# A change to a kernel

A Trainium2 kernel in Tile. Each change is traced through the code before it is run; then its result is given, and at the end why.

## The inputs

From the reference program:

~~~python
kernel_name = 'mk_flamingo_gated_d4_seqx_r8_c6f1cf'
~~~

The reference program's inputs, by name, type and shape:

~~~text
x: float32 [4, 256, 128]
ctx_1024: float32 [4, 256, 128]
mask_BxSxS2_bk0: bool [4, 256, 256]
g_xattn: float32 [4]
g_ffn: float32 [4]
L0_xattn_Wq: float32 [128, 128]
L0_xattn_Wk: float32 [128, 128]
L0_xattn_Wv: float32 [128, 128]
L0_xattn_Wo: float32 [128, 128]
L0_ffn_W_Q: float32 [128, 128]
L0_ffn_W_K: float32 [128, 128]
L0_ffn_W_O: float32 [128, 128]
L0_ffn_W_inv: float32 [128, 128]
L0_ffn_V_fwd: float32 [8, 128, 64]
L0_ffn_W_fwd: float32 [8, 128, 64]
L0_ffn_U_fwd: float32 [8, 128, 64]
L0_ffn_b_fwd: float32 [8, 128]
L0_ffn_V_inv: float32 [8, 128, 64]
L0_ffn_W_inv_exp: float32 [8, 128, 64]
L0_ffn_U_inv: float32 [8, 128, 64]
L0_ffn_b_inv: float32 [8, 128]
L0_ffn_router_w1: float32 [128, 128]
L0_ffn_router_b1: float32 [128]
L0_ffn_router_w2: float32 [8, 128]
L0_ffn_router_b2: float32 [8]
L0_ffn_alpha_bi: float32 []
L0_ffn_expert_bias: float32 [8]
L1_xattn_Wq: float32 [1024, 128]
L1_xattn_Wkv: float32 [2048, 128]
L1_xattn_Wo: float32 [128, 1024]
L1_xattn_nbias: float32 [1]
L1_ffn_centroids: float32 [8, 128]
L1_ffn_gamma: float32 [8, 128]
L1_ffn_beta: float32 [8, 128]
L1_ffn_W1: float32 [8, 512, 128]
L1_ffn_b1: float32 [8, 512]
L1_ffn_W2: float32 [8, 128, 512]
L1_ffn_b2: float32 [8, 128]
L2_ffn_kernel: float32 [128, 128]
L2_ffn_bias: float32 [128]
L2_ffn_a: float32 [128, 16]
L2_ffn_b: float32 [16, 128]
L3_xattn_ln_l_w: float32 [128]
L3_xattn_ln_l_b: float32 [128]
L3_xattn_ln_c_w: float32 [128]
L3_xattn_ln_c_b: float32 [128]
L3_xattn_Wq: float32 [128, 1024]
L3_xattn_Wkv: float32 [128, 2048]
L3_xattn_Wo: float32 [1024, 128]
L3_xattn_bo: float32 [128]
L3_ffn_gate_w: float32 [8, 128]
L3_ffn_gate_k: float32 [8, 128, 512]
L3_ffn_up_k: float32 [8, 128, 512]
L3_ffn_down_k: float32 [8, 512, 128]
L3_ffn_sh_gate: float32 [128, 256]
L3_ffn_sh_up: float32 [128, 256]
L3_ffn_sh_down: float32 [256, 128]
~~~

## The kernel

This version passes the check below. Parts that the changes do not touch are left out, as marked.

~~~python
import math
from contextlib import ExitStack
import numpy as np
import concourse.bass as bass
import concourse.tile as tile
from concourse import bass_isa, mybir
from concourse._compat import with_exitstack
from concourse.masks import make_identity
F32 = mybir.dt.float32
U8 = mybir.dt.uint8
I32 = mybir.dt.int32
AF = mybir.ActivationFunctionType
ALU = mybir.AluOpType
AX = mybir.AxisListType
P = 128
B, S, D = 4, 256, 128
T = S // P
G = 2
GT = G * T
GN = G * S
H = 16
E = 8
# ... lines 23 to 27 left out
def flamingo_kernel(ctx: ExitStack, tc: tile.TileContext, a: dict, out: bass.AP):
    nc = tc.nc
    const = ctx.enter_context(tc.tile_pool(name="const", bufs=1))
    wts = ctx.enter_context(tc.tile_pool(name="wts", bufs=1))
    work = ctx.enter_context(tc.tile_pool(name="work", bufs=2))
    small = ctx.enter_context(tc.tile_pool(name="small", bufs=4))
    dram = ctx.enter_context(tc.tile_pool(name="dram", bufs=2, space=bass.MemoryType.DRAM))
    psum = ctx.enter_context(tc.tile_pool(name="psum", bufs=2, space=bass.MemoryType.PSUM))
    def ps_mm(shape, name):
        return psum.tile(shape, F32, tag="mm", name=name, bufs=6)
    def ps_out(shape, name):
        return psum.tile(shape, F32, tag="po", name=name, bufs=2)
    def ps_pair(name):
        return [ps_mm([P, 512], f"{name}_{i}") for i in range(2)]
    def feat(name):
        return work.tile([P, GN], F32, tag="feat", name=name, bufs=8)
    def big(shape, name):
        return work.tile(shape, F32, tag="big", name=name, bufs=4)
    copies = [0]
    def evac(dst, src):
        copies[0] += 1
        if copies[0] % 2:
            nc.vector.tensor_copy(dst, src)
        else:
            nc.scalar.copy(dst, src)
# ... lines 53 to 57 left out
    def load(name, shape, src, tag=None):
# ... lines 59 to 67 left out
    def load_wide(i, src, down=False):
        t = wide0[:, i, :]
        if down:
            t = t.rearrange("p (c d) -> p c d", c=4)
            src = src.rearrange("(c p) d -> p c d", p=P)
        nc.sync.dma_start(out=t, in_=src)
        return t
    ctxT = load("ctxT", [P, B * S], a["ctxT"])
# ... lines 76 to 86 left out
    ):
# ... lines 88 to 90 left out
        f0b.append(load(bb, [E, D], a[bb]))
# ... lines 92 to 96 left out
    ctx_tm = load("ctx_tm", [P, B, T, D], a["ctx"].rearrange("b (t p) d -> p b t d", p=P))
    maskT = wts.tile([P, B, T, S], U8, name="maskT")
    nc.sync.dma_start(out=maskT, in_=a["maskT"].rearrange("b (t p) q -> p b t q", p=P))
    nb1 = load("nb1", [P, 1], a["L1x_nbias"].partition_broadcast(P))
    wq1 = load("wq1", [P, 1024], a["L1x_WqT"], tag="xwq")
    wkv1 = load("wkv1", [P, 2048], a["L1x_WkvT"], tag="xwkv")
    wo1 = load("wo1", [P, 8, D], a["L1x_WoT"].rearrange("(c p) d -> p c d", p=P), tag="xwo")
# ... lines 104 to 110 left out
    lnlw = load("lnlw", [P, 1], a["L3x_ln_l_w"])
    lnlb = load("lnlb", [P, 1], a["L3x_ln_l_b"])
    lncw = load("lncw", [P, 1], a["L3x_ln_c_w"])
    lncb = load("lncb", [P, 1], a["L3x_ln_c_b"])
    bo3 = load("bo3", [1, D], a["L3x_bo"])
    gwT = load("gwT", [P, E], a["L3f_gate_wT"])
    shg = load("shg", [P, 256], a["L3f_sh_gate"])
    shu = load("shu", [P, 256], a["L3f_sh_up"])
    shd = load("shd", [P, 2, D], a["L3f_sh_down"].rearrange("(c p) d -> p c d", p=P))
    ident = const.tile([P, P], F32, name="ident")
    make_identity(nc, ident)
    tri = const.tile([P, S], F32, name="tri")
    nc.gpsimd.memset(tri, 1.0)
    nc.gpsimd.affine_select(
        out=tri, in_=tri, pattern=[[1, S]], compare_op=ALU.is_ge, fill=0.0, base=0, channel_multiplier=-1
# ... lines 126 to 131 stand in the diff
        out=below, in_=below, pattern=[[1, E], [-1, E]], compare_op=ALU.is_gt, fill=0.0, base=0, channel_multiplier=0
    )
    nth = const.tile([1, 16, E], F32, name="nth")
    nc.gpsimd.iota(nth, pattern=[[1, 16], [0, E]], base=0, channel_multiplier=0, allow_small_or_imprecise_dtypes=True)
    zero = const.tile([P, D], F32, name="zero")
    nc.gpsimd.memset(zero, 0.0)
    nval = const.tile([P, T], F32, name="nval")
    nc.gpsimd.iota(nval, pattern=[[P, T]], base=1, channel_multiplier=1, allow_small_or_imprecise_dtypes=True)
    neghalf = const.tile([P, T], F32, name="neghalf")
    nc.gpsimd.memset(neghalf, -0.5)
    ones = const.tile([1, P], F32, name="ones")
    nc.gpsimd.memset(ones, 1.0)
    nmx = []
    for i in range(2):
# ... lines 146 to 152 stand in the diff
    nc.vector.tensor_tensor(row8, row8, ident.rearrange("p (j e) -> p j e", j=4), ALU.mult)
    nc.vector.tensor_reduce(ones8, row8.rearrange("p j e -> p (j e)"), AX.X, ALU.add)
    def values8(name):
# ... lines 156 to 165 stand in the diff
    rn = const.tile([P, T], F32, name="rn")
    nc.vector.reciprocal(rn, nval)
    gn0 = const.tile([P, T], F32, name="gn0")
    nc.vector.tensor_scalar(gn0, rn, tg[:, 4:5], None, ALU.mult)
    rbias0 = const.tile([P, E], F32, name="rbias0")
    nc.vector.tensor_tensor(rbias0, rb0, eb0, ALU.add)
    wmax = const.tile([P, 1], F32, name="wmax")
    nc.vector.tensor_reduce(wmax, wk2, AX.X, ALU.max, apply_absolute_value=True)
    wall = const.tile([P, 1], F32, name="wall")
    nc.gpsimd.partition_all_reduce(wall, wmax, P, bass_isa.ReduceOp.max)
    wscale = const.tile([P, 1], F32, name="wscale")
    nc.vector.tensor_scalar(wscale, wall, 1.0 / 7.0, None, ALU.mult)
    rscale = const.tile([P, 1], F32, name="rscale")
    nc.vector.reciprocal(rscale, wscale)
    wq2 = const.tile([P, D], F32, name="wq2")
    nc.vector.tensor_scalar(wq2, wk2, rscale, ROUND, ALU.mult, ALU.add)
    nc.vector.tensor_scalar(wq2, wq2, ROUND, 7.0, ALU.subtract, ALU.min)
    nc.vector.tensor_scalar(wq2, wq2, -8.0, wscale, ALU.max, ALU.mult)
    def layernorm(src, dst, name):
        st = small.tile([P, T, 6], F32, tag="bnst", name=f"st_{name}")
        mv = small.tile([P, T, 2], F32, tag="bnmv", name=f"mv_{name}")
        for t in range(T):
            nc.vector.bn_stats(st[:, t, :], src[:, t, :])
            nc.vector.bn_aggr(mv[:, t, :], st[:, t, :])
        ve = small.tile([P, T], F32, tag="bnve", name=f"ve_{name}")
        nc.gpsimd.tensor_scalar(ve, mv[:, :, 1], EPS, None, ALU.add)
        rs = small.tile([P, T], F32, tag="bnrs", name=f"rs_{name}")
        nc.gpsimd.tensor_tensor(rs, ve, neghalf, ALU.pow)
        for t in range(T):
            o, i = dst(t), src[:, t, :]
            if len(o.shape) > 2:
# ... lines 197 to 203 stand in the diff
        pt = ps_mm([P, S], f"pt_{name}")
        for t in range(T):
            nc.tensor.transpose(pt[:, t * P : (t + 1) * P], src[:, t, :], ident)
        evac(dst, pt)
    def project(w, src, name):
        pp = ps_mm([P, GN], f"pp_{name}")
        nc.tensor.matmul(pp, lhsT=w, rhs=src, start=True, stop=True)
        o = feat(name)
        evac(o, pp)
        return o
    def heads8(dst, product, engine, name):
        for cp in range(2):
            pt = ps_mm([P, 2, S], f"h8_{name}_{cp}")
            for ci in range(2):
                product(pt[:, ci, :], 2 * cp + ci)
            engine(dst[:, 2 * cp : 2 * cp + 2, :], pt)
    def turned_heads(src):
        def product(out, c):
            for t in range(T):
                nc.tensor.transpose(out[:, t * P : (t + 1) * P], src[:, t, c].rearrange("p j e -> p (j e)"), ident)
        return product
    def attention8(batches, start, finish, layer):
        rows = [slice(32 * j, 32 * j + 32) for j in range(4)]
        class Batch:
            def __init__(self, b):
                self.b, self.name = b, f"a{layer}_{b}"
                self.qp, self.kp, self.va = start(b)
                self.oT = [feat(f"oTp_{self.name}_{n}").rearrange("p (c q) -> p c q", c=2) for n in range(2)]
                self.qm = [feat(f"qm_{self.name}_{n}").rearrange("p (c q) -> p c q", c=2) for n in range(2)]
            def scores(self, c):
                self.sc = [ps_mm([P, T, S], f"sc_{self.name}_{c}_{j}") for j in range(4)]
                for qt in range(T):
                    for j, r in enumerate(rows):
                        nc.tensor.matmul(
                            self.sc[j][:, qt, :],
                            lhsT=self.qp[r, c, qt * P : (qt + 1) * P],
                            rhs=self.kp[r, c, :],
                            start=True,
                            stop=True,
                        )
# ... lines 244 to 246 left out
            def less_max(self, c):
                pm = ps_out([P, S], f"pm_{self.name}_{c}")
                for t in range(T):
                    nc.tensor.transpose(
                        pm[:, t * P : (t + 1) * P], nmx[c % 2][:, t].rearrange("p j e -> p (j e)"), ident
                    )
                nc.vector.tensor_tensor(self.qm[c // 2][:, c % 2, :], pm, self.qp[:, c, :], ALU.add)
            def weights(self, c):
                st = [ps_mm([P, T, S], f"st_{self.name}_{c}_{j}") for j in range(4)]
                for kt in range(T):
                    for j, r in enumerate(rows):
                        nc.tensor.matmul(
                            st[j][:, kt, :],
                            lhsT=self.kp[r, c, kt * P : (kt + 1) * P],
# ... lines 261 to 265 left out
                for n in range(2):
                    pw = work.tile([P, 2, T, S], F32, tag="pr", name=f"pw_{self.name}_{c}_{n}", bufs=4)
                    for i in range(2):
                        nc.scalar.activation(pw[:, i], st[2 * n + i], AF.Exp, scale=SCALE8)
                    out.append(pw)
                return out
            def values(self, c, pw):
                if c % 2 == 0:
                    self.po = ps_out([P, 2, S], f"po_{self.name}_{c}")
                for kt in range(T):
                    for j, r in enumerate(rows):
                        nc.tensor.matmul(
                            self.po[r, c % 2, :],
                            lhsT=self.va[:, kt, 4 * c + j, :],
                            rhs=pw[j // 2][:, j % 2, kt, :],
                            start=(kt == 0),
                            stop=(kt == T - 1),
                        )
# ... lines 284 to 290 stand in the diff
                    for c in range(4):
                        nc.tensor.transpose(
                            pf[:, 4 * c : 4 * c + 4, :].rearrange("p h e -> p (h e)"),
                            self.oT[c // 2][:, c % 2, t * P : (t + 1) * P],
                            ident,
                        )
                    nc.vector.reciprocal(rs[:, t, :], pf[:, :, 8])
                    nc.vector.tensor_tensor(
                        o[:, t], pf[:, :, 0:8], rs[:, t, :].unsqueeze(2).to_broadcast([P, H, 8]), ALU.mult
                    )
                return o.rearrange("p t h e -> p t (h e)")
        def after(a, c, pw):
            a.values(c, pw)
            if c == 3:
                finish(a.b, a.divided())
        a = Batch(batches[0])
        a.scores(0)
        a.maxima(0)
        behind, following = None, None
        for n in range(4 * len(batches)):
            c = n % 4
            if c == 2 and n // 4 + 1 < len(batches):
                following = Batch(batches[n // 4 + 1])
            ahead = a if c < 3 else following
            if ahead:
                ahead.scores((c + 1) % 4)
            a.less_max(c)
            if ahead:
                ahead.maxima((c + 1) % 4)
            pw = a.weights(c)
            if behind:
                after(*behind)
            behind = (a, c, pw)
            if c == 3:
# ... lines 325 to 422 stand in the diff
        nc.vector.tensor_tensor(o, o, idx8, ALU.mult)
        first = small.tile([P, GT], F32, tag="first", name=f"first_{name}")
        nc.vector.tensor_reduce(first, o, AX.X, ALU.min)
        nc.vector.tensor_tensor(o, idx8, first.unsqueeze(2).to_broadcast([P, GT, E]), ALU.is_equal)
        return o
    def softmax8(lg, n, name):
        m = small.tile([P, n], F32, tag="smm", name=f"smm_{name}")
        nc.vector.tensor_reduce(m, lg, AX.X, ALU.max)
        nc.vector.tensor_tensor(lg, lg, m.unsqueeze(2).to_broadcast([P, n, E]), ALU.subtract)
        nc.scalar.activation(lg, lg, AF.Exp)
        s = small.tile([P, n], F32, tag="sms", name=f"sms_{name}")
        nc.vector.tensor_reduce(s, lg, AX.X, ALU.add)
        nc.vector.reciprocal(s, s)
        nc.vector.tensor_tensor(lg, lg, s.unsqueeze(2).to_broadcast([P, n, E]), ALU.mult)
    def down(h, w, n, name):
        py = ps_out([P, GT, D], f"py_{name}")
# ... lines 439 to 447 left out
    for layer, k in ((1, 1), (3, 2)):
        for g in range(B // G):
            t = dram.tile([blocks(k) * BLOCK, D], F32, tag=f"rows{layer}", name=f"rows_f{layer}_{g}")
            nc.sync.dma_start(
                out=t.rearrange("(j p) d -> p j d", p=P), in_=zero.unsqueeze(1).to_broadcast([P, blocks(k), D])
            )
            slots_of[f"f{layer}_{g}"] = t
    class Routed:
        def __init__(self, hots, src, name):
# ... lines 457 to 487 left out
            base = small.tile([P, GT, E], F32, tag="base", name=f"base_{name}", bufs=2)
# ... lines 489 to 523 left out
        def run(self, weights, width, up):
# ... lines 525 to 528 left out
            def down(j, h, w):
# ... lines 530 to 532 left out
                nc.scalar.copy(self.ys[:, j, :], py)
                if j % 4 == 3 or j == n - 1:
                    nc.sync.dma_start(out=bv[:, j // 4 * 4 : j + 1, :], in_=self.ys[:, j // 4 * 4 : j + 1, :])
            behind = None
            for j in range(n):
                pt = ps_mm([P, P], f"pt_{name}_{j}")
                nc.tensor.transpose(pt, self.xs[:, j, :], ident)
                h, w = up(self, j, pt, f"{name}_{j}")
                if behind:
                    down(*behind)
                behind = (j, h, w)
            down(*behind)
            out = []
            for i, si in enumerate(self.slots):
                y = feat(f"yg_{name}_{i}").rearrange("p (t d) -> p t d", t=GT)
# ... lines 548 to 551 left out
                out.append(y)
            return out
    def start0(b):
        cb = ctxT[:, b * S : (b + 1) * S]
        qk = big([P, 2, 4, S], f"qk0_{b}")
        qp, kp = qk[:, 0], qk[:, 1]
        def key_heads(out, c):
            nc.tensor.matmul(out, lhsT=wk0[:, c, :], rhs=cb, start=True, stop=True)
        heads8(kp, key_heads, lambda o, i: nc.scalar.activation(o, i, AF.Identity, bias=ones8), f"kp0_{b}")
        va = values8(f"a0_{b}")
        pv = ps_mm([P, T, H, 8], f"pv0_{b}")
        for t in range(T):
            nc.tensor.matmul(
                pv[:, t].rearrange("p h e -> p (h e)"), lhsT=cb[:, t * P : (t + 1) * P], rhs=wv0, start=True, stop=True
# ... lines 566 to 579 stand in the diff
            nc.tensor.matmul(pf[:, t, :], lhsT=oT[:, t * P : (t + 1) * P], rhs=wo0, start=True, stop=True)
        nc.vector.scalar_tensor_tensor(x[b], pf, tg[:, 0:1], x[b], ALU.mult, ALU.add)
    for _ in attention8(range(B), start0, finish0, 0):
        pass
    for g in range(B // G):
        xT = feat(f"f0x_{g}")
        cT = feat(f"f0c_{g}")
        pc = ps_out([P, GN], f"f0pc_{g}")
        for i in range(G):
            xn = normed(x[G * g + i], f"x0f_{g}_{i}")
            transposed(xT[:, i * S : (i + 1) * S], xn, f"f0_{g}_{i}")
            nc.tensor.matmul(pc[:, i * S : (i + 1) * S], lhsT=xn[:, 0, :], rhs=tri, start=True, stop=False)
            nc.tensor.matmul(
                pc[:, i * S + P : (i + 1) * S], lhsT=xn[:, 1, :], rhs=tri[:, 0:P], start=False, stop=True
            )
        evac(cT, pc)
        q0 = project(f0["L0f_WQT"], xT, f"f0q_{g}")
        k0 = project(f0["L0f_WKT"], cT, f"f0k_{g}")
        qs = [q0, project(f0["L0f_WinvT"], q0, f"f0iq_{g}")]
        ks = [k0, project(f0["L0f_WinvT"], k0, f"f0ik_{g}")]
        plg = ps_out([P, 2, GT, E], f"f0lg_{g}")
        for br in range(2):
            ph = ps_mm([P, GN], f"f0ph_{g}_{br}")
            nc.tensor.matmul(ph, lhsT=f0["L0f_w1T"], rhs=qs[br], start=True, stop=True)
            hT = feat(f"f0h_{g}_{br}")
            nc.scalar.activation(hT, ph, AF.Gelu, bias=b1c0)
# ... lines 606 to 609 left out
        lg = small.tile([P, 2 * GT, E], F32, tag="lg", name=f"f0w_{g}")
# ... lines 611 to 619 left out
        for br in range(2):
# ... lines 621 to 630 left out
            wb = big([P, 4, GN], f"f0wb_{g}_{br}")
# ... lines 632 to 634 left out
            wB.append(wb)
        po = ps_out([P, GN], f"f0po_{g}")
        for br in range(2):
            nc.tensor.matmul(po, lhsT=f0b[br], rhs=wT[br], start=(br == 0), stop=False)
        def products(br, c):
            cs = slice(c * P, (c + 1) * P)
            pp = ps_pair(f"f0pp_{g}_{br}_{c}")
            nc.tensor.matmul(pp[0], lhsT=f0v[br][:, cs], rhs=qs[br], start=True, stop=True)
            nc.tensor.matmul(pp[1], lhsT=f0w[br][:, cs], rhs=ks[br], start=True, stop=True)
            pr = work.tile([P, 2, 512], F32, tag="pr", name=f"f0pr_{g}_{br}_{c}", bufs=4)
            nc.scalar.copy(pr[:, 0, :], pp[1])
            nc.vector.tensor_tensor(pr[:, 1, :], pp[0], pr[:, 0, :], ALU.mult)
            nc.gpsimd.tensor_tensor(pr[:, 0, :], wB[br][:, c, :], pr[:, 1, :], ALU.mult)
            return pr
        def summed(br, c, pr):
            nc.tensor.matmul(po, lhsT=f0u[br][:, c, :], rhs=pr[:, 0, :], start=False, stop=(br == 1 and c == 3))
        behind = []
        for br in range(2):
            for c in range(4):
                behind.append((br, c, products(br, c)))
                if len(behind) > 3:
                    summed(*behind.pop(0))
        for args in behind:
            summed(*args)
        oT = feat(f"f0o_{g}")
        evac(oT, po)
        pf = ps_mm([P, GT, D], f"f0pf_{g}")
        for t in range(GT):
            nc.tensor.matmul(pf[:, t, :], lhsT=oT[:, t * P : (t + 1) * P], rhs=f0["L0f_WOT"], start=True, stop=True)
# ... lines 664 to 670 stand in the diff
            pr = work.tile([P, 2, 512], F32, tag="pr", name=f"pr_{name}", bufs=4)
            for jj in range(2):
                nc.vector.scalar_tensor_tensor(pr[:, jj, :], sc[jj], 0.125, neg, ALU.mult, ALU.add)
# ... lines 674 to 686 stand in the diff
            f = normed(x[G * g + i], f"x1f_{g}_{i}", tag="fe")
            transposed(feT[:, i * S : (i + 1) * S], f, f"f1x_{g}_{i}")
            fe.append(f)
        ne = [normed(f, f"x1n_{g}_{i}", tag="ne") for i, f in enumerate(fe)]
        psc = ps_out([P, GT, E], f"f1sc_{g}")
        for t in range(GT):
            nc.tensor.matmul(psc[:, t, :], lhsT=feT[:, t * P : (t + 1) * P], rhs=centT, start=True, stop=True)
        sc = small.tile([P, GT, E], F32, tag="lg", name=f"f1s_{g}")
        nc.vector.tensor_copy(sc, psc)
        m = small.tile([P, GT], F32, tag="smm", name=f"f1m_{g}")
        nc.vector.tensor_reduce(m, sc, AX.X, ALU.max)
        hot = first_is_max(sc, m, f"f1_{g}")
        r = Routed([hot], lambda t: ne[t // T][:, t % T, :], f"f1_{g}")
        al = small.tile([P, GT], F32, tag="al", name=f"f1al_{g}")
        nc.scalar.activation(al, m, AF.Sigmoid)
        pw = ps_mm([E, GN], f"f1pw_{g}")
        for t in range(GT):
            nc.tensor.matmul(pw[:, t * P : (t + 1) * P], lhsT=hot[:, t, :], rhs=ident, start=True, stop=True)
        hotT = work.tile([E, GN], F32, tag="neg", name=f"f1hT_{g}")
        evac(hotT, pw)
        pb = ps_out([P, GT, D], f"f1pb_{g}")
        for t in range(GT):
            nc.tensor.matmul(pb[:, t, :], lhsT=hotT[:, t * P : (t + 1) * P], rhs=b2r, start=True, stop=True)
        acc = work.tile([P, GT, D], F32, tag="acc", name=f"f1acc_{g}")
# ... lines 711 to 720 stand in the diff
        e = r.expert(j, [mybir.EngineType.DVE])
        nc.vector.tensor_copy(st, we1[:, bass.ds(e, 1), 0:1030].rearrange("p o n -> p (o n)"))
        hT = work.tile([P, P], F32, tag="xT", name=f"xT_{name}")
        nc.vector.tensor_scalar(hT, pt, st[:, 1028:1029], st[:, 1029:1030], ALU.mult, ALU.add)
        pp = ps_mm([P, 4, P], f"ph_{name}")
        h = feat(f"h_{name}").rearrange("p (f q) -> p f q", f=4)
        for f in range(4):
            nc.tensor.matmul(
                pp[:, f, :], lhsT=st[:, f * P : (f + 1) * P], rhs=hT, start=True, stop=True
            )
        for f in range(4):
            ph, bf = pp[:, f, :], st[:, 1024 + f : 1025 + f]
            if f < 2:
                nc.scalar.activation(h[:, f, :], ph, AF.Relu, bias=bf)
            else:
                nc.vector.tensor_scalar(h[:, f, :], ph, bf, 0.0, ALU.add, ALU.max)
        return h, st[:, 512:1024]
    for g, (r, fe, al, acc) in enumerate(groups1):
        (y,) = r.run(we1, 1030, up1)
        nc.vector.tensor_tensor(acc, acc, y, ALU.add)
        for t in range(GT):
            ft = fe[t // T][:, t % T, :]
            xt = x[G * g + t // T][:, t % T, :]
            nc.vector.scalar_tensor_tensor(acc[:, t, :], acc[:, t, :], al[:, t : t + 1], ft, ALU.mult, ALU.add)
            nc.vector.scalar_tensor_tensor(xt, acc[:, t, :], tg[:, 5:6], xt, ALU.mult, ALU.add)
    we3 = expert_weights("we3", 1536, a["L3f_experts"])
    wq3 = load("wq3", [P, 1024], a["L3x_Wq"], tag="xwq")
    wkv3 = load("wkv3", [P, 2048], a["L3x_Wkv"], tag="xwkv")
    wo3 = load("wo3", [P, 8, D], a["L3x_Wo"].rearrange("(c p) d -> p c d", p=P), tag="xwo")
    def start2(b):
        xpad = big([P, 2, T, 4, 4, 32], f"xpad_{b}")
        nc.gpsimd.memset(xpad, 0.0)
        qk = big([P, 2, 4, S], f"qk2_{b}")
        qp, kp = qk[:, 0], qk[:, 1]
        for t in range(T):
            nc.gpsimd.tensor_copy(
                xpad[:, 1, t, :, :, 0:8], ctx_tm[:, b, t, :].rearrange("p (c j e) -> p c j e", c=4, j=4)
            )
        nc.gpsimd.memset(xpad[:, 1, :, :, :, 8:9], 1.0)
        heads8(kp, turned_heads(xpad[:, 1]), nc.scalar.copy, f"kp2_{b}")
        va = values8(f"a2_{b}")
        nc.gpsimd.tensor_copy(va[:, :, :, 0:8], ctx_tm[:, b].rearrange("p t (h e) -> p t h e", e=8))
        layernorm(x[b], lambda t: xpad[:, 0, t, :, :, 0:8], f"x2a_{b}")
        heads8(qp, turned_heads(xpad[:, 0]), nc.vector.tensor_copy, f"qp2_{b}")
        return qp, kp, va
# ... lines 766 to 772 stand in the diff
        z = work.tile([17, S], F32, tag="z", name=f"z_{b}", bufs=1)
        nc.gpsimd.memset(z, 1.0)
        evac(z[0:16, :], pz)
        pf = ps_mm([P, T, D], f"pf2_{b}")
        for t in range(T):
            ts = slice(t * P, (t + 1) * P)
            nc.tensor.matmul(pf[:, t, :], lhsT=xT[:, ts], rhs=wq2, start=True, stop=False)
            nc.tensor.matmul(pf[:, t, :], lhsT=z[:, ts], rhs=wb2, start=False, stop=True)
        nc.vector.scalar_tensor_tensor(x[b], pf, tg[:, 6:7], x[b], ALU.mult, ALU.add)
    for _ in attention8(range(B), start2, finish2, 2):
        pass
    def clipped_exp(sc, name):
        pr = work.tile([P, 2, 512], F32, tag="pr", name=f"pr_{name}", bufs=4)
        for jj in range(2):
# ... lines 787 to 807 stand in the diff
        nc.vector.tensor_tensor(dst, pp[1], sl, ALU.mult)
    def route3(g):
        xT = feat(f"f3x_{g}")
        xs = []
        for i in range(G):
            xn = normed(x[G * g + i], f"x3f_{g}_{i}", tag="ne")
            transposed(xT[:, i * S : (i + 1) * S], xn, f"f3_{g}_{i}")
            xs.append(xn)
        plg = ps_out([P, GT, E], f"f3lg_{g}")
        for t in range(GT):
            nc.tensor.matmul(plg[:, t, :], lhsT=xT[:, t * P : (t + 1) * P], rhs=gwT, start=True, stop=True)
        sc = small.tile([P, GT, E], F32, tag="lg", name=f"f3s_{g}")
        nc.vector.tensor_copy(sc, plg)
        softmax8(sc, GT, f"f3_{g}")
        m = small.tile([P, GT], F32, tag="top", name=f"f3m_{g}")
        nc.vector.tensor_reduce(m, sc, AX.X, ALU.max)
        hot1 = first_is_max(sc, m, f"f3a_{g}")
        rest = small.tile([P, GT, E], F32, tag="rest", name=f"f3r_{g}")
        nc.vector.scalar_tensor_tensor(rest, hot1, -2.0, sc, ALU.mult, ALU.add)
        m2 = small.tile([P, GT], F32, tag="top", name=f"f3m2_{g}")
        nc.vector.tensor_reduce(m2, rest, AX.X, ALU.max)
        hot2 = first_is_max(rest, m2, f"f3b_{g}")
        r = Routed([hot1, hot2], lambda t: xs[t // T][:, t % T, :], f"f3_{g}")
        hs = big([P, 2, GN], f"f3hs_{g}")
        for f in range(2):
            fs = slice(f * P, (f + 1) * P)
            pp = ps_pair(f"pp_f3sh_{g}_{f}")
            nc.tensor.matmul(pp[0], lhsT=shg[:, fs], rhs=xT, start=True, stop=True)
            nc.tensor.matmul(pp[1], lhsT=shu[:, fs], rhs=xT, start=True, stop=True)
            gated(hs[:, f, :], pp, f"f3sh_{g}_{f}")
        acc = work.tile([P, GT, D], F32, tag="acc", name=f"f3acc_{g}")
# ... lines 839 to 848 stand in the diff
        e = r.expert(j, [mybir.EngineType.DVE])
        nc.vector.tensor_copy(st, we3[:, bass.ds(e, 1), 0:1024].rearrange("p o n -> p (o n)"))
        e = r.expert(j, [mybir.EngineType.Activation])
        nc.scalar.copy(wd, we3[:, bass.ds(e, 1), 1024:1536].rearrange("p o n -> p (o n)"))
        xT = work.tile([P, P], F32, tag="xT", name=f"xT_{name}")
        nc.vector.tensor_copy(xT, pt)
        pp = ps_pair(f"pp_{name}")
        for i in range(2):
            for f in range(4):
                nc.tensor.matmul(
                    pp[i][:, f * P : (f + 1) * P],
                    lhsT=st[:, 512 * i + f * P : 512 * i + (f + 1) * P],
                    rhs=xT,
# ... lines 862 to 864 left out
        h = feat(f"h_{name}")
        gated(h, pp, name)
        return h.rearrange("p (f q) -> p f q", f=4), wd
    for g, (r, weight, acc) in enumerate(groups3):
        for y, w in zip(r.run(we3, 1536, up3), weight):
            for t in range(GT):
                nc.vector.scalar_tensor_tensor(
                    acc[:, t, :], y[:, t, :], w[:, t : t + 1], acc[:, t, :], ALU.mult, ALU.add
                )
        for i in range(G):
            b = G * g + i
            nc.vector.scalar_tensor_tensor(
                x[b], acc[:, i * T : (i + 1) * T, :], tg[:, 7:8], x[b], ALU.mult, ALU.add
# ... lines 878 to 967 left out
~~~

## The check

Each version is built for the chip and then run in the instruction-level simulator with its race detector on. The run must end, and the outputs must be finite and agree with the reference within bounds. A version can fail by a data race, a semaphore race, a deadlock, NaN or inf, wrong values, a read of memory that it has not written, or a refusal by the build. The simulator fills memory that was never written with NaN and refuses most reads of bytes that still belong to an earlier tile. Tile gives a tile its slot at its first write; tiles of one tag take their slots in the order in which the code first writes them, while other ready work may be reordered; a deadlock over slots is found when the kernel is built.

## Change 1, to the kernel above

~~~diff
--- before.py
+++ after.py
@@ -126,6 +126,17 @@
     )
     idx8 = const.tile([P, GT, E], F32, name="idx8")
     nc.gpsimd.iota(idx8, pattern=[[0, GT], [1, E]], base=-E, channel_multiplier=0, allow_small_or_imprecise_dtypes=True)
+    sel64 = const.tile([P, 2, P], F32, name="sel64")
+    nc.gpsimd.memset(sel64, 1.0)
+    nc.gpsimd.affine_select(
+        out=sel64.rearrange("p c (j r) -> p c j r", j=2),
+        in_=sel64.rearrange("p c (j r) -> p c j r", j=2),
+        pattern=[[-64, 2], [-32, 2], [0, 64]],
+        compare_op=ALU.is_equal,
+        fill=0.0,
+        base=0,
+        channel_multiplier=1,
+    )
     below = const.tile([P, E, E], F32, name="below")
     nc.gpsimd.memset(below, float(BLOCK))
     nc.gpsimd.affine_select(
@@ -146,7 +157,7 @@
         t = const.tile([P, T, 4, 32], F32, name=f"nmx{i}")
         nc.gpsimd.memset(t, 0.0)
         nmx.append(t)
-    row8 = work.tile([P, 4, 32], F32, tag="s1k", bufs=4, name="row8")
+    row8 = work.tile([P, 4, 32], F32, tag="s1k", bufs=3, name="row8")
     nc.gpsimd.memset(row8, 0.0)
     nc.gpsimd.memset(row8[:, :, 8:9], 1.0)
     ones8 = const.tile([P, 1], F32, name="ones8")
@@ -156,10 +167,6 @@
         t = work.tile([P, T, H, 32], F32, tag="va", name=f"va_{name}")
         nc.gpsimd.memset(t, 0.0)
         nc.gpsimd.memset(t[:, :, :, 8:9], 1.0)
-        return t
-    def values64(name):
-        t = work.tile([P, T, H, 65], F32, tag="va", name=f"va_{name}")
-        nc.gpsimd.memset(t[:, :, :, 64:65], 1.0)
         return t
     tg = const.tile([P, 8], F32, name="tg")
     nc.scalar.activation(tg, gates, AF.Tanh)
@@ -197,7 +204,7 @@
                 i = i.rearrange("p (c j e) -> p c j e", c=4, j=4)
             nc.vector.tensor_scalar(o, i, mv[:, t, 0:1], rs[:, t : t + 1], ALU.subtract, ALU.mult)
     def normed(src, name, tag="ln"):
-        o = work.tile([P, T, D], F32, tag=tag, name=name, bufs=3 if tag == "ln" else 4)
+        o = work.tile([P, T, D], F32, tag=tag, name=name, bufs=4 if tag == "fe" else 2)
         layernorm(src, lambda t: o[:, t, :], name)
         return o
     def transposed(dst, src, name):
@@ -284,7 +291,7 @@
                 if c % 2 == 1:
                     nc.vector.tensor_copy(self.oT[c // 2], self.po)
             def divided(self):
-                o = work.tile([P, T, H, 8], F32, tag="s1k", bufs=4, name=f"o_{self.name}")
+                o = work.tile([P, T, H, 8], F32, tag="s1k", bufs=3, name=f"o_{self.name}")
                 rs = small.tile([P, T, H], F32, tag="rs", name=f"rs_{self.name}")
                 for t in range(T):
                     pf = ps_mm([P, H, 32], f"pfo_{self.name}_{t}")
@@ -325,98 +332,132 @@
                 a, following = following, None
             yield
         after(*behind)
-    def wide_heads(w, src, name):
-        o = big([P, 8, S], name)
-        for cp in range(4):
-            pp = ps_mm([P, 2, S], f"pw_{name}_{cp}")
+    class Heads64:
+        def __init__(self, b, name):
+            self.b, self.name = b, name
+            self.qh = big([P, 8, S], f"qh_{name}")
+            self.kh = big([P, 8, S], f"kh_{name}")
+            self.va = work.tile([P, T, H, 64], F32, tag="va", name=f"va_{name}")
+            self.prs, self.oT, self.rs = {}, {}, {}
+        def wide(self, dst, w, src, cp):
+            pp = ps_mm([P, 2, S], f"pw_{self.name}_{cp}")
             for ci in range(2):
                 c = 2 * cp + ci
                 nc.tensor.matmul(pp[:, ci, :], lhsT=w[:, c * P : (c + 1) * P], rhs=src, start=True, stop=True)
-            evac(o[:, 2 * cp : 2 * cp + 2, :], pp)
-        return o
-    def attention64(qh, srcT, wkv, va, weigh, eps, wo, bias, x_b, gate, name):
-        kh = wide_heads(wkv[:, 0:1024], srcT, f"kh_{name}")
-        for t in range(T):
-            for n in range(2):
-                pv = ps_mm([P, 8, 64], f"pv_{name}_{t}_{n}")
-                nc.tensor.matmul(
-                    pv.rearrange("p h e -> p (h e)"),
-                    lhsT=srcT[:, t * P : (t + 1) * P],
-                    rhs=wkv[:, 1024 + 512 * n : 1024 + 512 * (n + 1)],
-                    start=True,
-                    stop=True,
-                )
-                evac(va[:, t, 8 * n : 8 * n + 8, 0:64], pv)
-        on = big([P, T, H, 64], f"on_{name}")
-        onf = on.rearrange("p t h e -> p t (h e)")
-        oT = big([P, 8, S], f"oT_{name}")
-        def scores(c):
-            sc = ps_pair(f"sc_{name}_{c}")
+            evac(dst[:, 2 * cp : 2 * cp + 2, :], pp)
+        def project(self, cp):
+            self.wide(self.qh, self.wq, self.qT, cp)
+            self.wide(self.kh, self.wkv, self.srcT, cp)
+        def project_values(self, t, n):
+            pv = ps_mm([P, 8, 64], f"pv_{self.name}_{t}_{n}")
+            nc.tensor.matmul(
+                pv.rearrange("p h e -> p (h e)"),
+                lhsT=self.srcT[:, t * P : (t + 1) * P],
+                rhs=self.wkv[:, 1024 + 512 * n : 1024 + 512 * (n + 1)],
+                start=True,
+                stop=True,
+            )
+            evac(self.va[:, t, 8 * n : 8 * n + 8, :], pv)
+        def scores(self, c):
+            sc = ps_pair(f"sc_{self.name}_{c}")
             for kt in range(T):
                 for jj in range(2):
                     r = slice(64 * jj, 64 * jj + 64)
                     nc.tensor.matmul(
                         sc[jj][:, kt * S : (kt + 1) * S],
-                        lhsT=kh[r, c, kt * P : (kt + 1) * P],
-                        rhs=qh[r, c, :],
+                        lhsT=self.kh[r, c, kt * P : (kt + 1) * P],
+                        rhs=self.qh[r, c, :],
                         start=True,
                         stop=True,
                     )
-            return weigh(sc, f"{name}_{c}")
-        def values(c, pr):
-            po = ps_out([P, T, 2, 65], f"po_{name}_{c}")
-            for qt in range(T):
-                for jj in range(2):
-                    for kt in range(T):
+            self.prs[c] = self.weigh(sc, f"{self.name}_{c}")
+        def values(self, cp):
+            po = ps_out([P, 2, S], f"po_{self.name}_{cp}")
+            ps = ps_mm([P, S], f"ps_{self.name}_{cp}")
+            pr = [self.prs.pop(2 * cp + ci) for ci in range(2)]
+            for ci in range(2):
+                for kt in range(T):
+                    for jj in range(2):
                         nc.tensor.matmul(
-                            po[:, qt, jj, :],
-                            lhsT=pr[:, jj, kt * S + qt * P : kt * S + (qt + 1) * P],
-                            rhs=va[:, kt, 2 * c + jj, :],
+                            po[64 * jj : 64 * jj + 64, ci, :],
+                            lhsT=self.va[:, kt, 4 * cp + 2 * ci + jj, :],
+                            rhs=pr[ci][:, jj, kt * S : (kt + 1) * S],
                             start=(kt == 0),
                             stop=(kt == T - 1),
                         )
-            rs = small.tile([P, T, 2], F32, tag="rs", name=f"rs_{name}_{c}")
-            if eps is None:
-                nc.vector.reciprocal(rs, po[:, :, :, 64])
+            for kt in range(T):
+                for k in range(4):
+                    nc.tensor.matmul(
+                        ps[32 * k : 32 * k + 32, :],
+                        lhsT=tri[:, P : P + 32],
+                        rhs=pr[k // 2][:, k % 2, kt * S : (kt + 1) * S],
+                        start=(kt == 0),
+                        stop=(kt == T - 1),
+                    )
+            self.oT[cp] = feat(f"oT_{self.name}_{cp}").rearrange("p (c q) -> p c q", c=2)
+            nc.scalar.copy(self.oT[cp], po)
+            rs = self.rs[cp] = work.tile([P, S], F32, tag="s1k", bufs=3, name=f"rs_{self.name}_{cp}")
+            if self.eps is None:
+                nc.vector.reciprocal(rs, ps)
             else:
-                nc.vector.tensor_scalar(rs, po[:, :, :, 64], eps, None, ALU.add)
+                nc.vector.tensor_scalar(rs, ps, self.eps, None, ALU.add)
                 nc.vector.reciprocal(rs, rs)
-            nc.vector.tensor_tensor(
-                on[:, :, 2 * c : 2 * c + 2, :],
-                po[:, :, :, 0:64],
-                rs.unsqueeze(3).to_broadcast([P, T, 2, 64]),
-                ALU.mult,
-            )
-        def turned(cp):
-            pt = ps_mm([P, 2, S], f"pt_{name}_{cp}")
+        def divide(self, cp):
+            pb = ps_mm([P, 2, S], f"pb_{self.name}_{cp}")
             for ci in range(2):
-                c = 2 * cp + ci
-                for t in range(T):
-                    nc.tensor.transpose(
-                        pt[:, ci, t * P : (t + 1) * P], onf[:, t, c * P : (c + 1) * P], ident
+                nc.tensor.matmul(pb[:, ci, :], lhsT=sel64[:, ci, :], rhs=self.rs[cp], start=True, stop=True)
+            nc.vector.tensor_tensor(self.oT[cp], self.oT[cp], pb, ALU.mult)
+        def output(self):
+            pf = ps_mm([P, T, D], f"pf_{self.name}")
+            for t in range(T):
+                if self.bias is not None:
+                    nc.tensor.matmul(pf[:, t, :], lhsT=ones, rhs=self.bias, start=True, stop=False)
+                for c in range(8):
+                    nc.tensor.matmul(
+                        pf[:, t, :],
+                        lhsT=self.oT[c // 2][:, c % 2, t * P : (t + 1) * P],
+                        rhs=self.wo[:, c, :],
+                        start=(c == 0 and self.bias is None),
+                        stop=(c == 7),
                     )
-            nc.scalar.copy(oT[:, 2 * cp : 2 * cp + 2, :], pt)
-        prs = {0: scores(0), 1: scores(1)}
-        for c in range(8):
-            if c + 2 < 8:
-                prs[c + 2] = scores(c + 2)
-            values(c, prs.pop(c))
-            if c % 2 == 0 and c > 0:
-                turned(c // 2 - 1)
-        turned(3)
-        pf = ps_mm([P, T, D], f"pf_{name}")
+            nc.vector.scalar_tensor_tensor(x[self.b], pf, self.gate, x[self.b], ALU.mult, ALU.add)
+    def attention64(batches, start, done):
+        a = start(batches[0])
+        a.project(0)
+        a.scores(0)
+        a.scores(1)
         for t in range(T):
-            if bias is not None:
-                nc.tensor.matmul(pf[:, t, :], lhsT=ones, rhs=bias, start=True, stop=False)
-            for c in range(8):
-                nc.tensor.matmul(
-                    pf[:, t, :],
-                    lhsT=oT[:, c, t * P : (t + 1) * P],
-                    rhs=wo[:, c, :],
-                    start=(c == 0 and bias is None),
-                    stop=(c == 7),
-                )
-        nc.vector.scalar_tensor_tensor(x_b, pf, gate, x_b, ALU.mult, ALU.add)
+            for n in range(2):
+                a.project_values(t, n)
+        behind, following = None, None
+        for n in range(4 * len(batches)):
+            cp, last = n % 4, n // 4 + 1 == len(batches)
+            if cp < 3:
+                a.project(cp + 1)
+                a.scores(2 * cp + 2)
+                a.scores(2 * cp + 3)
+            elif not last:
+                following.project(0)
+                following.scores(0)
+                following.scores(1)
+            a.values(cp)
+            if behind:
+                behind[0].divide(behind[1])
+                if behind[1] == 3:
+                    behind[0].output()
+                    done(behind[0].b)
+            behind = (a, cp)
+            if cp == 1 and not last:
+                following = start(batches[n // 4 + 1])
+            if cp >= 2 and not last:
+                following.project_values(cp - 2, 0)
+                following.project_values(cp - 2, 1)
+            if cp == 3:
+                a = following
+            yield
+        behind[0].divide(3)
+        behind[0].output()
+        done(behind[0].b)
     def first_is_max(s, m, name):
         o = small.tile([P, GT, E], F32, tag="hot", name=f"hot_{name}")
         nc.vector.tensor_tensor(o, s, m.unsqueeze(2).to_broadcast([P, GT, E]), ALU.is_equal)
@@ -566,14 +607,14 @@
             )
         evac(va[:, :, :, 0:8], pv)
         xn = normed(x[b], f"x0a_{b}")
-        xT = work.tile([P, S], F32, tag="s1k", bufs=4, name=f"xT0_{b}")
+        xT = work.tile([P, S], F32, tag="s1k", bufs=3, name=f"xT0_{b}")
         transposed(xT, xn, f"x0_{b}")
         def query_heads(out, c):
             nc.tensor.matmul(out, lhsT=wq0[:, c, :], rhs=xT, start=True, stop=True)
         heads8(qp, query_heads, nc.vector.tensor_copy, f"qp0_{b}")
         return qp, kp, va
     def finish0(b, o):
-        oT = work.tile([P, S], F32, tag="s1k", bufs=4, name=f"oT0_{b}")
+        oT = work.tile([P, S], F32, tag="s1k", bufs=3, name=f"oT0_{b}")
         transposed(oT, o, f"o0_{b}")
         pf = ps_mm([P, T, D], f"pf0_{b}")
         for t in range(T):
@@ -664,7 +705,7 @@
         for t in range(GT):
             xt = x[G * g + t // T][:, t % T, :]
             nc.vector.scalar_tensor_tensor(xt, pf[:, t, :], gn0[:, t % T : t % T + 1], xt, ALU.mult, ALU.add)
-    def attend1(b):
+    def start1(b):
         neg = work.tile([P, 512], F32, tag="neg", name=f"neg_{b}")
         nc.vector.tensor_scalar(neg, maskT[:, b].rearrange("p t q -> p (t q)"), -1e32, None, ALU.mult)
         def sparse(sc, name):
@@ -674,13 +715,13 @@
             nc.scalar.activation(pr, pr, AF.Relu, bias=nb1)
             nc.gpsimd.tensor_tensor(pr, pr, pr, ALU.mult)
             return pr
+        a = Heads64(b, f"a1_{b}")
+        a.weigh, a.eps, a.wq, a.wkv, a.wo, a.bias, a.gate = sparse, 1e-32, wq1, wkv1, wo1, None, tg[:, 1:2]
+        a.srcT = ctxT[:, b * S : (b + 1) * S]
         xn = normed(x[b], f"x1a_{b}")
-        xT = work.tile([P, S], F32, tag="s1k", bufs=4, name=f"xT1_{b}")
-        transposed(xT, xn, f"x1_{b}")
-        qh = wide_heads(wq1, xT, f"qh1_{b}")
-        attention64(
-            qh, ctxT[:, b * S : (b + 1) * S], wkv1, values64(f"a1_{b}"), sparse, 1e-32, wo1, None, x[b], tg[:, 1:2], f"a1_{b}"
-        )
+        a.qT = work.tile([P, S], F32, tag="qT", name=f"xT1_{b}")
+        transposed(a.qT, xn, f"x1_{b}")
+        return a
     def route1(g):
         fe, feT = [], feat(f"f1x_{g}")
         for i in range(G):
@@ -711,10 +752,11 @@
         nc.vector.tensor_copy(acc, pb)
         return r, fe, al, acc
     groups1 = []
-    for g in range(B // G):
-        for i in range(G):
-            attend1(G * g + i)
-        groups1.append(route1(g))
+    def done1(b):
+        if b % G == G - 1:
+            groups1.append(route1(b // G))
+    for _ in attention64(range(B), start1, done1):
+        pass
     we1 = expert_weights("we1", 1030, a["L1f_experts"])
     def up1(r, j, pt, name):
         st = work.tile([P, 1030], F32, tag="pr", name=f"st_{name}", bufs=4)
@@ -766,7 +808,7 @@
     def finish2(b, o):
         nc.vector.scalar_tensor_tensor(x[b], o, tg[:, 2:3], x[b], ALU.mult, ALU.add)
         xn = normed(x[b], f"x2f_{b}")
-        xT = work.tile([P, S], F32, tag="s1k", bufs=4, name=f"xT2_{b}")
+        xT = work.tile([P, S], F32, tag="s1k", bufs=3, name=f"xT2_{b}")
         transposed(xT, xn, f"x2_{b}")
         pz = ps_mm([16, S], f"pz_{b}")
         nc.tensor.matmul(pz, lhsT=wa2, rhs=xT, start=True, stop=True)
@@ -787,21 +829,22 @@
             nc.vector.tensor_scalar(pr[:, jj, :], sc[jj], 88.0, -88.0, ALU.min, ALU.max)
         nc.scalar.activation(pr, pr, AF.Exp, scale=0.125)
         return pr
-    def affine_transposed(src, w, bias, name):
+    def affine_transposed(src, w, bias, name, tag):
         pt = ps_mm([P, S], f"pt_{name}")
         for t in range(T):
             nc.tensor.transpose(pt[:, t * P : (t + 1) * P], src[:, t, :], ident)
-        o = work.tile([P, S], F32, tag="s1k", name=name, bufs=4)
+        o = work.tile([P, S], F32, tag=tag, name=name)
         nc.vector.tensor_scalar(o, pt, w, bias, ALU.mult, ALU.add)
         return o
-    def attend3(b):
+    def start3(b):
+        a = Heads64(b, f"a3_{b}")
+        a.weigh, a.eps, a.wq, a.wkv, a.wo, a.bias, a.gate = clipped_exp, None, wq3, wkv3, wo3, bo3, tg[:, 3:4]
         cn = normed(ctx_tm[:, b], f"c3_{b}")
-        cnT = affine_transposed(cn, lncw, lncb, f"cT3_{b}")
+        a.srcT = affine_transposed(cn, lncw, lncb, f"cT3_{b}", "cT")
         xl = normed(x[b], f"x3a_{b}")
         ll = normed(xl, f"x3l_{b}")
-        lT = affine_transposed(ll, lnlw, lnlb, f"lT3_{b}")
-        qh = wide_heads(wq3, lT, f"qh3_{b}")
-        attention64(qh, cnT, wkv3, values64(f"a3_{b}"), clipped_exp, None, wo3, bo3, x[b], tg[:, 3:4], f"a3_{b}")
+        a.qT = affine_transposed(ll, lnlw, lnlb, f"lT3_{b}", "qT")
+        return a
     def gated(dst, pp, name):
         sl = feat(f"sl_{name}")
         nc.scalar.activation(sl, pp[0], AF.Silu)
@@ -839,10 +882,11 @@
         nc.scalar.copy(acc, down(hs, shd, 2, f"f3s_{g}"))
         return r, (m, m2), acc
     groups3 = []
-    for g in range(B // G):
-        for i in range(G):
-            attend3(G * g + i)
-        groups3.append(route3(g))
+    def done3(b):
+        if b % G == G - 1:
+            groups3.append(route3(b // G))
+    for _ in attention64(range(B), start3, done3):
+        pass
     def up3(r, j, pt, name):
         st = work.tile([P, 1024], F32, tag="pr", name=f"st_{name}", bufs=4)
         wd = work.tile([P, 512], F32, tag="neg", name=f"wd_{name}")
~~~

### Trace

1. The diff in order.
   - New const `sel64` [P,2,P], filled by a memset and an `affine_select`.
   - `row8`, `o_`, `xT0`, `oT0`, `xT2`: tag `s1k` from 4 to 3 bufs.
   - `values64` removed; `normed` goes to 4 bufs for `fe` and 2 for `ln` and `ne`.
   - `wide_heads` and `attention64` become `Heads64` plus a generator. Tags: `big`, `va`, `feat`, `s1k`, PSUM `mm` and `po`.
   - `attend1` and `attend3` become `start1` and `start3`, with new tags `qT` and `cT` at 2 bufs.
   - `route1` and `route3` are now called from `done1` and `done3`.

2. `sel64`: the affine value is p - 64c - 32j, and `is_equal` keeps 1.0 where it is zero. So sel64[p,c,64j+r] is 1 only at p = 64c+32j. The view "p c (j r)" has counts 2, 2, 64, matching the pattern. The whole tile is memset first, and both instructions are on GpSimd in SBUF. Tile orders them.

3. Column sums: `lhsT=tri[:, P : P + 32]`. `tri` keeps 1.0 where q - p >= 0; for q in 128..159 and p <= 127 this always holds, so all 32 columns are ones. Rows 32k..32k+31 of `ps` hold the sum of `pr[k // 2][:, k % 2]`, with k = 2ci+jj. In `divide`, output row 64j+r of chunk ci receives rs[64ci+32j], which is k = 2ci+j. The indices agree. All 128 rows of `ps` are written (k = 0..3), so no unwritten row is multiplied by zero.

4. Could 0 times inf arise in the broadcast? For layer 1, `tensor_scalar(rs, ps, self.eps...)` gives at least 1e-32, whose reciprocal of 1e32 is finite in fp32. An empty row gives 0 * 1e32 = 0. For layer 3 the clipped exponentials are positive, so `reciprocal(rs, ps)` is finite.

5. Values: `po[64 * jj : 64 * jj + 64, ci, :]`, head 4cp+2ci+jj. At cp=0, heads 0..3; at cp=3, heads 12..15. The score layout is keys on partitions and (kt, q) free, so `rhs=pr[ci][:, jj, kt * S : (kt + 1) * S]` contracts keys. The result has partition 64jj+e and chunk c = 2cp+ci, the row order of `self.wo[:, c, :]`. `output` reads `oT[c // 2][:, c % 2, ...]`, the same chunk.

6. Accumulation bits: inside one ci the order is kt0/jj0, kt0/jj1, kt1/jj0, kt1/jj1. Does the jj1 start clear jj0? The Trainium skill's PSUM page says a first matmul clears the bank only over the quadrants it writes: jj0 covers 0 and 1, jj1 covers 2 and 3. The ci=1 starts come after ci=0 has finished, and data is not cleared. `ps` has four groups in four quadrants. `po` is 2*256*4 = 2048 bytes, one bank. Contractions use all 128 rows, so no two row tiles share a bank here. In `scores`, the two row tiles write `sc[0]` and `sc[1]`, separate banks.

7. Generator, first trips. Before the loop: project(0) writes chunks 0,1; scores 0,1; all four value blocks. n=0: project(1), scores 2,3, values(0). n=1: project(2), scores 4,5, values(1), divide(0), start(1). n=2: project(3), scores 6,7, values(2), divide(1), then value blocks (0,0) and (0,1) of batch 1. n=3: batch 1 project(0), scores 0,1; values(3); divide(2); value blocks (1,0),(1,1). n=4: values(0) of batch 1 reads a fully written `va`; then divide(3), `output`, `done(0)`. At n=15, `following` still names batch 3, so `a = following` is harmless; the tail divides, outputs and calls done(3).

8. `pr`, 4 bufs: scores 0..3 fill four by n=0, values(0) frees two before scores 4,5. At n=3 the live ones are 6, 7 and the next batch's 0, 1: four. No fifth is first written before a release in code order.

9. `big`, 4 bufs: `qh` and `kh` of batch 1 are first written at n=3, with batch 0's last read at n=2. `hs` in `route3` comes at n=8, beside three live tiles (`qh` and `kh` of batch 2 and the routing's `xs`). `feat`, 8 bufs: four `oT` of the old batch plus one new at n=4, so five; routing starts after `output` has read its four. Routing's visible use is `xT` or `feT` and a `sl`.

10. `neg`, 2 bufs: neg_0 until n=2, neg_1 from n=1, neg_2 at n=5. `hotT` at n=8 coexists with neg_2; neg_3 at n=9 waits for the `pb` matmuls, already issued. `qT` and `cT`: batch b+1 is written at 4b+1, batch b last read by project(3) at 4b+2: two live. `va`: batch b+1 at 4b+2, batch b ends at 4b+3, two live; batch b+2 comes later. `s1k`: two `rs` at most, under 3.

11. `ln` at 2: in `start3`, `cn` is read by its transposes before `ll` needs a slot; `xl` and `ll` are the two live. `fe` keeps 4 for both groups. `ne` at 2: each group creates two. If `Routed` kept reading them in `run`, group 1 would block; the printed part of `run` reads `self.xs`. The deciding lines of `Routed` are left out.

12. PSUM `mm`: `sc` pairs are drained by `weigh`, and `ps`, `pb`, `pf` are each read straight after being filled. `po` is copied by ScalarE at once. Six and two slots suffice in code order. `tensor_tensor(self.oT[cp], self.oT[cp], pb, ALU.mult)` has one PSUM input, legal for VectorE; no GpSimd operand is in PSUM.

13. Space per partition: sel64 +1024, `s1k` -1024, `ln` -1024, `ne` -2048, `qT` and `cT` +4096, `va` 2*(8320-8192) = -256. Net +768 bytes. The total cannot be formed from the printed lines.

14. Order of data: `done1(1)` follows `output` of batches 0 and 1, so `route1(0)` sees both updated x tiles, and start1(b+1) reads only x[b+1], which no earlier batch writes. The closures `sparse` each hold their own `neg`.

15. Forecast: a pass. The riskiest new access is the interleaved accumulation into quadrants of one bank in `values`, closed by `po[64 * jj : 64 * jj + 64, ci, :]` keeping open groups in separate quadrants. What remains is the unseen source reads in `Routed` with `ne` at 2, and 768 bytes of growth.

Verdict before the run: it passes the check (chance of passing: 82 in 100).

### Result

The version passed the check. It also gave the right result on a Trainium2 chip.

## Why change 1 passed

A near version produced NaN or inf:

~~~text
NonfiniteError: st_x1f_1_0_2922 has 2 nonfinite elements, 0.26041666666666663%
~~~

From that version to this one:

~~~diff
--- before.py
+++ after.py
@@ -339,5 +339,5 @@
             self.kh = big([P, 8, S], f"kh_{name}")
             self.va = work.tile([P, T, H, 64], F32, tag="va", name=f"va_{name}")
-            self.prs, self.oT = {}, {}
+            self.prs, self.oT, self.rs = {}, {}, {}
         def wide(self, dst, w, src, cp):
             pp = ps_mm([P, 2, S], f"pw_{self.name}_{cp}")
@@ -397,14 +397,14 @@
             self.oT[cp] = feat(f"oT_{self.name}_{cp}").rearrange("p (c q) -> p c q", c=2)
             nc.scalar.copy(self.oT[cp], po)
-            self.rs = work.tile([P, S], F32, tag="s1k", bufs=3, name=f"rs_{self.name}_{cp}")
+            rs = self.rs[cp] = work.tile([P, S], F32, tag="s1k", bufs=3, name=f"rs_{self.name}_{cp}")
             if self.eps is None:
-                nc.vector.reciprocal(self.rs, ps)
+                nc.vector.reciprocal(rs, ps)
             else:
-                nc.vector.tensor_scalar(self.rs, ps, self.eps, None, ALU.add)
-                nc.vector.reciprocal(self.rs, self.rs)
+                nc.vector.tensor_scalar(rs, ps, self.eps, None, ALU.add)
+                nc.vector.reciprocal(rs, rs)
         def divide(self, cp):
             pb = ps_mm([P, 2, S], f"pb_{self.name}_{cp}")
             for ci in range(2):
-                nc.tensor.matmul(pb[:, ci, :], lhsT=sel64[:, ci, :], rhs=self.rs, start=True, stop=True)
+                nc.tensor.matmul(pb[:, ci, :], lhsT=sel64[:, ci, :], rhs=self.rs[cp], start=True, stop=True)
             nc.vector.tensor_tensor(self.oT[cp], self.oT[cp], pb, ALU.mult)
         def output(self):
~~~

The new generator issues `a.values(cp)` before `behind[0].divide(behind[1])`, so the division runs one pair of chunks late. The easiest break is between those calls. At n=1, `values(1)` makes its reciprocals before `divide(0)` uses the earlier ones. The passing code keeps both: `rs = self.rs[cp] = work.tile(...)` is stored per pair and `divide` reads `rhs=self.rs[cp]`. Three `s1k` slots hold the two live tiles.

The near version kept a single `self.rs`. Its `divide(0)`, `divide(1)` and `divide(2)` read the reciprocals of pairs 1, 2 and 3. Only `divide(3)` was right, because by then `values(0)` had run on the next batch's object, or nothing followed.

In layer 1 the weights pass through Relu and a square, so a head's sum may be zero and its reciprocal about 1e32. With its own head that multiplies a zero numerator; with another head's it can multiply a nonzero one. The huge result enters `x`, and the square inside `bn_stats` likely overflows. The message fits: `st_x1f_1_0` holds the statistics of x[2] in `route1(1)`, and 2 nonfinite of 768 (128 × 6) is 0.2604%. The rule that a stored attribute holds only its last assignment comes from the code; the overflow path is inferred.

The trace in hindsight. Step 7 comes nearest to deciding it: it lists values(1) before divide(0). Step 10 counts "two `rs` at most", which covers slots, and step 4 gives the 1e32 case. No step asks whether `divide` finds the reciprocals of its own pair, and step 15 names the interleaved accumulation as the main risk instead, so the near version's fault was not examined. The pass settles the doubts on `ne` at 2 buffers and on 768 bytes of growth. Step 11 rested on the left-out lines of `Routed`, and step 13 could not form the total.

To carry over. When a change delays a consumer until after the next producer call, check that each value passed between them through an object is stored per item, not in one attribute, besides counting its slots.
